# A change to a kernel

A Trainium2 kernel in raw Bass for eight cores. Each change is traced through the code before it is run; then its result is given, and at the end why.

## The inputs

From the reference program:

~~~python
kernel_name = 'mk_macaron_d1_jaxref_1024_c2f859'
def setup_inputs(seed: int = 0):
    np.random.seed(seed)
    _w = jnp.asarray
    def _L0_attn_setup():
        import jax, jax.numpy as jnp
        import numpy as np
        D_MODEL = 1024
        key = jax.random.key(seed)
        kx, kq, kk, kv = jax.random.split(key, 4)
        B, T, D = (4, 2048, D_MODEL)
        bound = np.sqrt(6.0 / D) / np.sqrt(3.0)
        x = jax.random.normal(kx, (B, T, D), dtype=jnp.float32)
        w_q = jax.random.uniform(kq, (D, D), jnp.float32, -bound, bound)
        w_k = jax.random.uniform(kk, (D, D), jnp.float32, -bound, bound)
        w_v = jax.random.uniform(kv, (D, D), jnp.float32, -bound, bound)
        return {'x': x, 'w_q': w_q, 'w_k': w_k, 'w_v': w_v}
    _L0_attn_in = _L0_attn_setup()
    def _L0_ffn_setup():
        import jax, jax.numpy as jnp
        import numpy as np
        EPS = 1e-05
        def _quantize(W):
            gamma = jnp.mean(jnp.abs(W))
            return jnp.clip(jnp.round(W / (gamma + EPS)), -1.0, 1.0)
        key = jax.random.key(seed)
        k_x, k_w1, k_b1, k_w2, k_b2 = jax.random.split(key, 5)
        n_embd = 1024
        d_ff = 4 * n_embd
        B, S = (4, 4096)
        bound1 = 1.0 / np.sqrt(n_embd)
        bound2 = 1.0 / np.sqrt(d_ff)
        x = jax.random.normal(k_x, (B, S, n_embd), dtype=jnp.float32)
        W1 = jax.random.uniform(k_w1, (d_ff, n_embd), jnp.float32, -bound1, bound1)
        b1 = jax.random.uniform(k_b1, (d_ff,), jnp.float32, -bound1, bound1)
        W2 = jax.random.uniform(k_w2, (n_embd, d_ff), jnp.float32, -bound2, bound2)
        b2 = jax.random.uniform(k_b2, (n_embd,), jnp.float32, -bound2, bound2)
        return {'x': x, 'W1': W1, 'b1': b1, 'W2': W2, 'b2': b2}
    _L0_ffn_in = _L0_ffn_setup()
    _d = {
        "L0_attn_x": _L0_attn_in["x"],
        "L0_attn_w_q": _L0_attn_in["w_q"],
        "L0_attn_w_k": _L0_attn_in["w_k"],
        "L0_attn_w_v": _L0_attn_in["w_v"],
        "L0_ffn_W1": _L0_ffn_in["W1"],
        "L0_ffn_b1": _L0_ffn_in["b1"],
        "L0_ffn_W2": _L0_ffn_in["W2"],
        "L0_ffn_b2": _L0_ffn_in["b2"],
    }
    _x0 = _d["L0_attn_x"]
    _d["L0_attn_x"] = jax.random.normal(jax.random.fold_in(jax.random.key(seed), 1), (16, 2048, 1024), dtype=_x0.dtype)
    del _x0
    return _d
~~~

## The kernel

This version passes the check below. Parts that the changes do not touch are left out, as marked.

~~~python
import numpy as np
import ml_dtypes
from contextlib import ExitStack
import concourse.bass as bass
import concourse.mybir as mybir
from concourse.bass_utils import run_bass_kernel_spmd
F32 = mybir.dt.float32
BF16 = mybir.dt.bfloat16
F16 = mybir.dt.float16
FP8 = mybir.dt.float8e4
ALU = mybir.AluOpType
ACTF = mybir.ActivationFunctionType
AX = mybir.AxisListType.X
D = 1024
DC = D // 128
T = 2048
NSEQ = 2
F = 4096
FC = F // 128
FS = F // 512
UT = 4
UPS = T // (UT * 128)
NU = NSEQ * UPS
EPS_LN = 1e-5
EPS_Q = 1e-5
N_CORES = 8
ORDER = [("FA", 0), ("AT", 0)]
for _c in range(NU - 1):
    ORDER += [("FA", _c + 1), ("FB", _c), ("AT", _c + 1)]
ORDER += [("FB", NU - 1)]
QUERIES = "Q0 Q1 Q2 Q3 Q4 Q5 Q6 Q7 A0 V0 S0 A1 "
ENTRY, ENTRIES = {}, []
for _kind, _c in ORDER:
    if (_kind, _c) not in (("FA", 0), ("AT", 0)):
        ENTRY[_kind, _c] = len(ENTRIES)
        ENTRIES += [("V", 0), ("V", 1)] if _kind == "AT" else [("P", _n) for _n in range(7)]
STEPS = (
    QUERIES + "S1 S2 S3 B0 V1 V2 A2 B1 V3 V4 A3 B2 V5 T0 B3 V6 T1 V7 O0 R0 T2 O1 T3 O2 X0 O3",
    QUERIES + "S1 B0 A2 V1 B1 V2 S2 A3 V3 B2 S3 V4 V5 B3 V6 T0 V7 T1 O0 R0 T2 O1 T3 O2 X0 O3",
    QUERIES + "B0 A2 V1 B1 S1 V2 A3 V3 B2 S2 V4 V5 B3 S3 V6 T0 V7 T1 R0 O0 T2 O1 T3 O2 X0 O3",
    QUERIES + "B0 A2 V1 B1 V2 S1 V3 A3 V4 B2 S2 V5 V6 B3 S3 T0 V7 T1 R0 O0 T2 O1 T3 O2 X0 O3",
)
FIRST = ("Q0 Q1 Q2 Q3 Q4 A0 Q5 B0 Q6 A1 Q7 V0 S0 S1 S2 S3 B1 V1 V2 A2 B2 V3 V4 A3 B3 V5 T0 V6 T1 V7 "
         "R0 O0 T2 O1 T3 O2 X0 O3")
LAST = ("Q0 Q1 Q2 Q3 Q4 Q5 Q6 Q7 V0 S0 V1 V2 S1 V3 V4 S2 V5 V6 S3 T0 V7 T1 "
        "O0 A0 T2 B0 O1 A1 P0 T3 B1 O2 A2 P1 B2 O3 A3 B3 P2 P3 X0")
FREED = [0, 1, 2, 3, 11] + list(range(4, 11))
SLOT = [13, 14, 15, 12] + FREED
W1_SLOT = {j: FREED[j // 4 * 3 + j % 4 - 1] for j in range(16) if j % 4}
MAGIC = 1.5 * 2 ** 23
SUM_ORDER = [5, 6, 7, 0, 1, 2, 3, 4]
SUM_SLOT = [SUM_ORDER[k % 3] % 3 for k in range(6)]
DVE_SUMS = (3, 7, 11, 14)
PRODUCTS = ("A11", "S1", "A12", "S2", "S3", "A22", "S4")
BANK = {"A11": ("A", (0, 2)), "S1": ("Y", (0, 1)), "A12": ("A", (1, 3)), "S2": ("A", (0, 2)),
        "S3": ("A", (0, 2)), "A22": ("A", (0, 2)), "S4": ("Y", (0, 1))}
BLOCK = {"A11": (0, 0), "S1": (1, 1), "A12": (0, 0), "S2": (0, 1), "S3": (1, 1), "A22": (1, 0), "S4": (0, 1)}
OPENS = ("A11", "S1", "A12")
A_USES, Y_USES = (4, 1, 4, 1), (2, 2)
SEQ = [("P1", 0), ("P2", 0), ("P2", 1), ("P6", 0), ("P5", 0), ("P7", 0)]
for _q in range(1, FS):
    SEQ += [("P1", _q)] + ([("P2", _q + 1)] if _q + 1 < FS else [])
    SEQ += [("P4", _q - 1), ("P6", _q), ("P3", _q - 1), ("P5", _q), ("P7", _q)]
SEQ += [("F", 0), ("P4", FS - 1), ("P3", FS - 1)]
PIECES = (("P1",), ("P2",), ("P6", "P5", "P7"), ("P3", "P4"))
PIECE_END = {"P1": 0, "P2": 1, "P7": 2, "P3": 3}
W1_AT = {"P1": 0, "P2": 1, "P6": 2, "P5": 3, "P7": 4, "P3": 5, "P4": 6}
BLOCKS = [({"P1": "C11", "P7": "C22", "P3": "C12"}[n], q) for n, q in SEQ if n in ("P1", "P7", "P3")]
H_HALF = 1 + max(k for k, (n, q) in enumerate(BLOCKS) if q < FS // 2)
LN_AT = {}
for _i in range(4):
    _k = BLOCKS.index(("C11", 2 * _i))
    LN_AT[_k] = ("first", _i)
    LN_AT[_k + 1 if _i else _k] = ("second", _i) if _i else ("both", _i)
    LN_AT[_k + 3] = ("norm", _i)
    LN_AT[_k + 4] = ("turn", _i)
PASSES = 2 * NU - 1
class Ring:
    def __init__(self, n):
        self.c = [0] * n
        self.p = 0
    def take(self):
        b = self.p
        self.p = (b + 1) % len(self.c)
        self.c[b] += 1
        return b, self.c[b]
    def again(self, b):
        self.c[b] += 1
        return self.c[b]
    def skip(self, m):
        for _ in range(m):
            self.take()
    def more(self, uses):
        for b, n in enumerate(uses):
            self.c[b] += n
    def used(self, b):
        return self.c[b]
def products(A, Y):
    at = {}
    for q in range(FS):
        for n in ("P1", "P6", "P7", "P4"):
            at[n, q] = (q % 2, A.again(q % 2))
        at["P2", q] = (2 + q % 2, A.again(2 + q % 2))
        for n in ("P5", "P3"):
            at[n, q] = (q % 2, Y.again(q % 2))
    return at
def build_program():
    nc = bass.Bass("TRN2", target_bir_lowering=False, dynamic_dma_scratch_size=2048)
    x = nc.dram_tensor("x", [NSEQ * T, D], F32, kind="ExternalInput").ap()
    w1t = nc.dram_tensor("w1t", [16, 128, 2048], F32, kind="ExternalInput").ap()
    w2t = nc.dram_tensor("w2t", [16, 128, 2048], F32, kind="ExternalInput").ap()
    wqT = nc.dram_tensor("wqT", [128, DC, D], F32, kind="ExternalInput").ap()
    wkT = nc.dram_tensor("wkT", [2, 128, DC, 512], F32, kind="ExternalInput").ap()
    wv = nc.dram_tensor("wv", [2, 128, DC, 512], F32, kind="ExternalInput").ap()
    b1r = nc.dram_tensor("b1r", [128, FC], F32, kind="ExternalInput").ap()
    b2r = nc.dram_tensor("b2r", [128, D], F32, kind="ExternalInput").ap()
    idm = nc.dram_tensor("id128", [128, 128], BF16, kind="ExternalInput").ap()
    onesf = nc.dram_tensor("onesf", [128, 128], F32, kind="ExternalInput").ap()
    mask = nc.dram_tensor("mask", [128, 128], BF16, kind="ExternalInput").ap()
    out = nc.dram_tensor("out", [NSEQ * T, D], F32, kind="ExternalOutput").ap()
    w1b = nc.dram_tensor("w1b", [FS, 128, 4096], FP8, kind="Internal").ap()
    w1q = nc.dram_tensor("w1q", [FS, 128, 4096], FP8, kind="Internal").ap()
    lnx = nc.dram_tensor("lnx", [3 * NU, 16, 32, 4, 256], F16, kind="Internal").ap()
    lnk = nc.dram_tensor("lnk", [3 * NU, 16, 32, 4, 256], BF16, kind="Internal").ap()
    w2s = nc.dram_tensor("w2s", [7, 128, 16 * 512], FP8, kind="Internal").ap()
    wv_d = nc.dram_tensor("wv_d", [2, 128, DC, 512], BF16, kind="Internal").ap()
    ctx = ExitStack()
    def SB(name, shape, dt):
        return ctx.enter_context(nc.sbuf_tensor(name, shape, dt))
    big = SB("big", [128, 16 * 2048], F32)
    big_bf = big.bitcast(BF16)
    big_h = big.bitcast(F16)
    big_f8 = big.bitcast(FP8)
    def slot(s):
        return big[:, s * 2048:(s + 1) * 2048]
    def w_slot(mat, j):
        if mat == 0 and j % 4 == 0:
            return hb_f[:, j // 4 * 2048:(j // 4 + 1) * 2048]
        return slot(SLOT[j] if mat == 1 else W1_SLOT[j])
    def w_sem(mat, j):
        if mat == 0 and j % 4 == 0:
            return dF[17 + j // 4], 16
        if mat == 0:
            return dF[W1_SLOT[j]], 16
        return dF[SLOT[j]], 32 if j >= 4 else 16
    V0, K0, AV0, XB0, X1 = 0, 4 * 4096, 8 * 4096, 10 * 4096, 11 * 2048
    def V_(j, lo, hi):
        return big_bf[:, V0 + j * D + lo:V0 + j * D + hi]
    def K_(ci, lo, hi):
        return big_bf[:, K0 + ci * T + lo:K0 + ci * T + hi]
    def AV_(h, ci, lo, hi):
        o = AV0 + h * 4096 + ci * 512
        return big_bf[:, o + lo:o + hi]
    rg = SB("rg", [128, 20480], FP8)
    rg_h = rg.bitcast(F16)
    tsum = rg_h[:, 0:3072].rearrange("p (k e) -> p k e", k=3)
    def W1S_(s, fh):
        o = 8192 + s * 4096 + fh * 2048
        return rg[:, o:o + 2048]
    def W1_(s):
        return rg[:, 8192 + s * 4096:8192 + (s + 1) * 4096]
    def W1P_(parity):
        o = 6144 + (1 - parity) * 7168
        return rg[:, o:o + 7168]
    def W2Q_(s):
        return rg[:, 0:8192] if s == 0 else big_f8[:, (12 + s) * 8192:(13 + s) * 8192]
    def W2_(fc, k):
        o = k * 4096 + fc % 8 * 512
        return W2Q_(fc // 8)[:, o:o + 512]
    WQT = big_bf[:, V0:V0 + 8192].rearrange("p (c d) -> p c d", c=DC)
    WKT = [big_bf[:, V0 + 8192 + hf * 4096:V0 + 8192 + (hf + 1) * 4096].rearrange("p (c d) -> p c d", c=DC)
           for hf in range(2)]
    def W2S_(r, fc):
        o = (13 + r) * 8192 + fc * 512
        return big_f8[:, o:o + 512]
    def WV_(c, h, ci):
        if c == 0:
            o = V0 + (1 + h) * 4096
        else:
            o = (13 + (ENTRY["AT", c] + h) % 3) * 4096
        return big_bf[:, o + ci * 512:o + (ci + 1) * 512]
    spare = big_f8[:, 2 * K0:2 * K0 + 2 * DC * T].rearrange("p (c b) -> p c b", c=DC)[:, :, 1024:3072]
    tb2 = [big_f8[:, 80 * 1024:88 * 1024].rearrange("p (c b) -> p c b", c=4), spare[:, 0:4]]
    def RL_(k):
        if k < 6:
            return W1_(SUM_SLOT[k]).rearrange("p (f b) -> p f b", f=2)
        return spare[:, 2 * k - 8:2 * k - 6]
    def W2B_(j, k, piece):
        return W2Q_(2 * j + piece)[:, k * 4096:(k + 1) * 4096]
    x03 = SB("x03", [128, 4 * D], F32)
    def X_(c, i):
        if c % 2 == 0:
            return x03[:, i * D:(i + 1) * D]
        return big[:, X1 + i * D:X1 + (i + 1) * D]
    hb = SB("hb", [128, FC * 512], BF16)
    hb_f = hb.bitcast(F32)
    hb_t = hb[:, :].rearrange("p (f t) -> p f t", f=FC)
    def tile(pair, i):
        return pair + 2 * (1 - i)
    def A_(i, j, pair):
        t = tile(pair, i)
        return hb_t[:, j * 16:(j + 1) * 16, t * 128:(t + 1) * 128]
    s3 = SB("s3", [128, 2, 16, 128], BF16)
    tb = s3.bitcast(FP8).reshape([128, 2, 4096])
    part = s3.bitcast(F32).reshape([128, 4, 2, 256])
    id_h = part.bitcast(F16).reshape([128, 4096])[:, 0:128]
    P1_PART, P7_PART = part[:, 0], part[:, 1]
    def P6_PART(q):
        return part[:, 2 + q % 2]
    def h_(fc, lo, hi):
        return hb[:, fc * 512 + lo:fc * 512 + hi]
    def hq_(q, fh, th):
        o = (4 * q + 2 * fh) * 512
        return hb[:, o:o + 1024].rearrange("p (s t) -> p s t", s=2)[:, :, th * 256:(th + 1) * 256]
    def Q_(co, lo, hi):
        return hb[:, co * 512 + lo:co * 512 + hi]
    def P_(i, lo, hi):
        return hb[:, 4096 + i * 2048 + lo:4096 + i * 2048 + hi]
    def PT_(i, lo, hi):
        return hb[:, 12288 + i % 2 * 2048 + lo:12288 + i % 2 * 2048 + hi]
# ... lines 221 to 225 left out
    XT = (xa, big_h[:, XB0:XB0 + 4096])
    def sum_buffer(k):
        if k % 4 < 2:
            return tb[:, k % 4]
        return xa_f8[:, (k % 4 - 2) * 4096:(k % 4 - 1) * 4096]
    def xt_(kind, th, d):
        v = XT[kind == "FB"].rearrange("p (b c i) -> p b c i", c=DC, i=32)
        return v[:, th * 8:(th + 1) * 8, d * 4:(d + 1) * 4, :]
    def ts_(k):
        return tsum[:, k].rearrange("p (b c i) -> p b c i", c=4, i=32)
# ... lines 236 to 257 left out
    def PS(name):
        return ctx.enter_context(nc.psum_tensor(name, [128, 512], F32))
# ... lines 260 to 265 left out
    def SEM(name):
        return ctx.enter_context(nc.semaphore(name))
# ... lines 268 to 314 left out
    def place(c):
        return c % UPS
    def x_sem(c, i):
        return (c % 2) * 4 + i
# ... lines 319 to 338 left out
        return at
    LN = ln_index()
    def steps(c):
        text = FIRST if c == 0 else STEPS[place(c)] if c + 1 < NU else LAST
        return [(w[0], int(w[1])) for w in text.split()]
    def next_norm(c):
        return ("LN1", c + 1) if c + 1 < NU else ("LN3", c)
    def pass_of(kind, c):
        return [k for k in ORDER if k[0] != "AT"].index((kind, c)) - 1
    def tile_of(which, c, i):
        return LN[which, c] - 2 * UT + i
    def wait_turned(e, which, c):
        u = LN[which, c] // 4
        e.wait_ge(dT[u % 2], 64 * (u // 2))
    def sync_prog(e):
        A, Y = Ring(4), Ring(2)
        def load_x(c, i):
            e.dma_start(out=X_(c, i), in_=x[(c * UT + i) * 128:(c * UT + i + 1) * 128, :]
                        ).then_inc(dX[x_sem(c, i)], 16)
        def ln_write(which, c, i):
            n = tile_of(which, c, i)
            src, dst = (ym, lnk) if which == "LN2" else (ym_h, lnx)
            e.wait_ge(v_tr, n + 1)
            e.dma_start(out=dst[n // 4, (n % 4) * 4:(n % 4 + 1) * 4].rearrange("a j q e -> (a j) (q e)"),
                        in_=src[:, :]).then_inc(dWr, 16)
        def ln_read(which, c):
            n = tile_of(which, c, 0)
            if which == "LN2":
                src = lnk[n // 4]
                dst = xa_bf
            else:
                src = lnx[n // 4]
                dst = XT[which == "LN3"]
            e.wait_ge(dWr, 16 * (n + UT))
            for q in range(4):
                e.dma_start(out=dst[32 * q:32 * q + 32, 0:4096].rearrange("j (a e) -> j a e", a=16),
                            in_=src[:, :, q, :].rearrange("a j e -> j a e")).then_inc(dT[n // 4 % 2], 16)
        def sides_out(n, at):
            e.wait_ge(g_t, 8 * (n + 1))
            e.dma_start(out=w2s[PRODUCTS.index(at)].rearrange("p (c b) -> p c b", c=4), in_=tb2[n % 2]
                        ).then_inc(dTB[n % 2], 16)
        def load_w2(k, s):
            e.dma_start(out=slot(s), in_=w2t[k]).then_inc(dF[s], 16)
        def start():
            for j in range(16):
                if j == 6:
                    for i in range(UT):
                        load_x(0, i)
                    e.dma_start(out=b2h[:], in_=b2r).then_inc(dB2, 16)
                e.dma_start(out=w_slot(0, j), in_=w1t[j]).then_inc(w_sem(0, j)[0], 16)
            for k in range(4):
                load_w2(k, SLOT[k])
            k = 4
            for j in range(16):
                e.wait_ge(s_q, j + 1)
                if j % 4:
                    load_w2(k, SLOT[k])
                    k += 1
                for fs in {15: (FS - 3, FS - 2, FS - 1)}.get(j, (j // 2,) if j % 2 and j // 2 < FS - 3 else ()):
                    e.dma_start(out=w1b[fs], in_=W1_(fs % 3)).then_inc(dS1[fs % 3], 16)
            def reload(k):
                fs = SUM_ORDER[k]
                e.wait_ge(dS1[fs % 3], 16 * len([f for f in range(FS) if f % 3 == fs % 3]))
                e.dma_start(out=RL_(k), in_=w1b[fs].rearrange("p (f b) -> p f b", f=2)).then_inc(dRL[k - 3], 16)
            def sums_out(k):
                e.wait_ge(v_w1, 4 * (k + 1))
                e.dma_start(out=w1q[SUM_ORDER[k]], in_=sum_buffer(k)).then_inc(dTS[k % 4], 16)
            sums_out(0)
            reload(3)
            sums_out(1)
            reload(4)
            e.wait_ge(s_q, 16 + 9)
            for i in range(UT):
                load_x(1, i)
            sums_out(2)
            reload(5)
            e.wait_ge(s_q, 32)
            reload(6)
            reload(7)
            for j, k, at in ((0, 0, "A11"), (1, 0, "A12"), (1, 1, "S4")):
                for piece in range(2):
                    e.dma_start(out=w2s[PRODUCTS.index(at), :, piece * 4096:(piece + 1) * 4096],
                                in_=W2B_(j, k, piece)).then_inc(dB, 16)
            sides_out(0, "S3")
            sums_out(3)
            sides_out(1, "S1")
            for k in range(4, FS):
                sums_out(k)
            for i in range(4):
                e.wait_ge(dTS[i], 16 * FS // 4)
            for g in range(4):
                load_w1(0, g)
        def load_entry(n):
            if n >= len(ENTRIES):
                return
            what, k = ENTRIES[n]
            s = 13 + n % 3
            if what == "P":
                e.dma_start(out=big_f8[:, s * 8192:(s + 1) * 8192], in_=w2s[k]).then_inc(dW2[n % 3], 16)
            else:
                e.dma_start(out=big_bf[:, s * 4096:(s + 1) * 4096], in_=wv_d[k].rearrange("p c d -> p (c d)")
                            ).then_inc(dW2[n % 3], 16)
        def load_w1(n, g):
            fs, to, sem = n % FS, W1P_(n % 2), dW1[n % 2][g]
            if g < 2:
                e.dma_start(out=to[:, g * 1024:(g + 1) * 1024], in_=w1b[fs, :, g * 1024:(g + 1) * 1024]
                            ).then_inc(sem, 16)
            elif g == 2:
                e.dma_start(out=to[:, 2048:5120], in_=w1q[fs, :, 0:3072]).then_inc(sem, 16)
            else:
                e.dma_start(out=to[:, 5120:6144], in_=w1q[fs, :, 3072:4096]).then_inc(sem, 16)
                e.dma_start(out=to[:, 6144:7168], in_=w1b[fs, :, 3072:4096]).then_inc(sem, 16)
        def hooks(kind, c):
            if kind == "FA":
                return ("LN3", c - 1) if c > 0 else None
            return ("LN2", c + 1) if c + 1 < NU else None
        def first_loads():
            e.wait_ge(dB, 96)
            e.wait_ge(g_t, 16)
            for g in range(4):
                load_w1(1, g)
            sides_out(3, "A22")
        def ffn1(kind, c):
            if kind == "FA" and c == 0:
                A.skip(FC)
                return
            at = products(A, Y)
            norm = hooks(kind, c)
            for name, q in SEQ:
                n = pass_of(kind, c) * FS + q + 2
                if name in PIECE_END:
                    b, u = at[name, q]
                    e.wait_ge(fullY[b] if name == "P3" else fullA[b], u)
                    if n < PASSES * FS:
                        load_w1(n, PIECE_END[name])
                if norm and name == "P7" and q % 2 == 1:
                    ln_write(*norm, q // 2)
                if pass_of(kind, c) == 0 and name == "P3" and 1 <= q <= 3:
                    for i in range(2):
                        e.wait_ge(dTB[i], 32)
                    load_entry(q - 1)
        def attention(c):
            which, cc = next_norm(c)
            for kind, n in steps(c):
                if kind == "Q":
                    A.take()
                elif kind == "V":
                    b, u = Y.take()
                    if n % 4 == 3 and c > 0 and (n == 3 or c + 1 == NU):
                        e.wait_ge(fullY[b], u)
                        load_entry(ENTRY["AT", c] + n // 4 + 3)
                    elif n == 7:
                        last = b, u
                elif kind == "B" and c + 1 < NU:
                    ln_write(which, cc, n)
                    if c == 0 and n == 1:
                        sides_out(2, "S2")
                elif kind == "R":
                    ln_read(which, cc)
                    if c == 0:
                        first_loads()
                    else:
                        e.wait_ge(fullY[last[0]], last[1])
                        load_entry(ENTRY["AT", c] + 4)
                elif kind == "S":
                    A.skip(place(c) + 1)
                elif kind == "O":
                    (A, Y)[n % 2].skip(2)
        def ffn2(kind, c):
            if kind == "FA" and c == 0:
                A.skip(4)
                Y.skip(2)
                return
            def store(i, free, b, u):
                e.wait_ge(free[b], u)
                e.dma_start(out=out[(c * UT + i) * 128:(c * UT + i + 1) * 128, :], in_=X_(c, i)
                            ).then_inc(dO[x_sem(c, i)], 16)
            for q, name in enumerate(PRODUCTS):
                ring, full, free = {"A": (A, fullA, freeA), "Y": (Y, fullY, freeY)}[BANK[name][0]]
                (b0, b1) = BANK[name][1]
                u0 = ring.again(b0)
                u1 = ring.again(b1)
                e.wait_ge(full[b1], u1)
                if kind == "FA" or name not in ("A22", "S4"):
                    load_entry(ENTRY[kind, c] + q + 3)
                if q == 0 and hooks(kind, c):
                    ln_read(*hooks(kind, c))
                if kind == "FB" and name == "A22":
                    store(tile(0, 1), free, b0, u0)
                    store(tile(1, 1), free, b1, u1)
                    load_entry(ENTRY[kind, c] + q + 3)
                if kind == "FB" and name == "S4":
                    store(tile(0, 0), free, b0, u0)
                    store(tile(1, 0), free, b1, u1)
                    if c + 2 < NU:
                        for i in range(UT):
                            e.wait_ge(dO[x_sem(c, i)], 16 * (c // 2 + 1))
                            load_x(c + 2, i)
                    load_entry(ENTRY[kind, c] + q + 3)
        start()
        Y.skip(2)
        for kind, c in ORDER:
            if kind == "AT":
                attention(c)
            else:
                ffn1(kind, c)
                ffn2(kind, c)
                if kind == "FA" and c == 0:
                    A.skip(20)
        for i in range(8):
            e.wait_ge(dO[i], 16 * (NU // 2))
    def tensor_prog(e):
        A, Y, R = Ring(4), Ring(2), Ring(2)
        state = {"ff2": 0, "keys": [], "rows": [], "last": []}
        def open_bank(ring, free):
            b, u = ring.take()
            if u > 1:
                e.wait_ge(free[b], u - 1)
            return b, u
        def flipped(which, i, ps, idm):
            n = LN[which, 0] + i
            src = [(xm, ym), (xm_h, ym_h)][which == "LN1"][n % 2]
            e.wait_ge(v_xm, n + 1)
            for ci in range(DC):
                m = e.transpose(ps[:, ci * 128:(ci + 1) * 128], src[:, ci * 128:(ci + 1) * 128], idm)
            return m
        def first_rows():
            e.wait_ge(v_id, 1)
            for i in range(UT):
                b, u = open_bank(R, freeT)
                state["rows"].append((b, u))
                flipped("LN1", i, pTh[b], id_h).then_inc(fullT[b], 1)
        def last_rows(i):
            b, u = open_bank(R, freeT)
            src = (xm_h, ym_h)[i % 2]
            state["last"].append((b, u))
            e.wait_ge(v_id, 2)
            e.wait_ge(v_xm, LN["LN3", NU - 1] + i + 1)
            for ci in range(DC):
                m = e.transpose(pTh[b][:, ci * 128:(ci + 1) * 128], src[:, ci * 128:(ci + 1) * 128], id_last)
            m.then_inc(fullT[b], 1)
        def first_keys(i):
            b, u = open_bank(A, freeA)
            state["keys"].append((b, u))
            flipped("LN2", i, pAb[b], id_sb[:]).then_inc(fullA[b], 1)
        def transposed(which, c):
            if (which, c) == ("LN3", NU - 1):
                for b, u in state["last"]:
                    e.wait_ge(freeT[b], u)
                return
            wait_turned(e, which, c)
        def wide(ps, w):
            return ps[:, 0:w].rearrange("p (b i) -> p b i", i=32)
        def gamma(mat):
            b, u = open_bank(Y, freeY)
            if mat == 0:
                e.wait_ge(s_abs, 16)
            else:
                e.wait_ge(s_abs, 32 - len(DVE_SUMS))
                e.wait_ge(v_abs, len(DVE_SUMS))
            e.matmul(pY[b][:, 0:16], ones_sb[:], gp[:, mat, :], start=True, stop=True
                     ).then_inc(fullY[b], 1)
        def product_a():
            e.wait_ge(dQ, 16)
            state["a"] = []
            for n in range(16):
                kb, hf = n % DC, n // DC
                if kb == 0:
                    e.wait_ge(dK[hf], 16)
                if n == 5:
                    first_keys(UT - 1)
# ... lines 610 to 630 left out
        def product1(name, q, at, kind, c):
# ... lines 632 to 634 left out
            x, need = {"P1": (xt_(kind, 0, 0), 0), "P2": (xt_(kind, 0, 1), 0), "P6": (ts_(1), 2),
                       "P5": (ts_(0), 1), "P7": (xt_(kind, 1, 0), 3), "P3": (xt_(kind, 1, 1), 0),
                       "P4": (ts_(2), 4)}[name]
            if q == 0 and need:
                e.wait_ge(v_t, 4 * pass_of(kind, c) + need)
# ... lines 640 to 651 left out
        def ffn1(kind, c):
# ... lines 653 to 657 left out
            for name, q in SEQ:
                if name == "F":
                    for p in (FS // 2 - 2, FS // 2 - 1):
                        b, u = at["P4", p]
                        e.wait_ge(freeA[b], u)
                    e.wait_ge(v_h, 3 * FS * pass_of(kind, c) + H_HALF)
# ... lines 664 to 666 left out
        def h_ready(fc):
            if fc >= FC - 4:
                e.wait_ge(freeA[fc % 4], state["h"][fc % 4])
        def ffn2(kind, c):
            if kind == "FA" and c == 0:
                state["h"] = [A.used(b) for b in range(4)]
                banks = []
                for i in range(UT):
                    ring, free, full, ps = ((A, freeA, fullA, pA), (A, freeA, fullA, pA),
                                            (Y, freeY, fullY, pY), (R, freeT, fullT, pT))[i]
                    for dh in range(2):
                        b, u = open_bank(ring, free)
                        banks.append((ps[b], full[b]))
                order = [(fc, i) for fc in range(FC // 2) for i in range(UT)]
                order += [(fc, i) for i in range(UT) for fc in range(FC // 2, FC)]
                for fc, i in order:
                    if fc % 2 == 0 and i == 0:
                        e.wait_ge(s_q, 16 + fc // 2 + 1)
                    if i == 0:
                        h_ready(fc)
                    for dh in range(2):
                        ps, full = banks[2 * i + dh]
                        m = e.matmul(ps[:], h_(fc, i * 128, (i + 1) * 128),
                                     W2_(fc, dh),
                                     start=(fc == 0), stop=(fc == FC - 1))
                        if fc == FC - 1:
                            m.then_inc(full, 1)
                    if fc == FC - 1 and i > 0:
                        first_keys(i - 1)
                return
            for q in range(7):
                for pair in range(2):
                    if (q, pair) != (0, 0):
                        product2(kind, c, q, pair)
            state["ff2"] += 1
# ... lines 702 to 729 left out
            def queries(co):
                if co % 4 == 0 and c == 0:
                    for b, u in state["a"][co // 4 * DC + 4:(co // 4 + 1) * DC]:
                        e.wait_ge(freeA[b], u)
                b, u = open_bank(A, freeA)
                for ci in range(DC):
                    m = e.matmul(pA[b][:], AV_(co // 4, ci, co % 4 * 128, (co % 4 + 1) * 128),
                                 K_(ci, col, col + 512), start=(ci == 0), stop=(ci == DC - 1))
                m.then_inc(fullA[b], 1)
                exp_at["Q", co] = (b, u)
# ... lines 740 to 767 left out
            def p_transposes(i):
                nj = p * 4 + i + 1
                for j0 in range(0, nj, 8):
                    b, u = open_bank(R, freeT)
                    for j in range(j0, min(j0 + 8, nj)):
                        if j % 4 == 0:
                            eb, eu = exp_at[i, j // 4]
                            e.wait_ge(freeA[eb], eu)
                        m = e.transpose(pTb[b][:, (j - j0) * 128:(j - j0 + 1) * 128],
                                        P_(i, j * 128, (j + 1) * 128), id_sb[:])
                    m.then_inc(fullT[b], 1)
                    pt_at[i, j0 // 8] = (b, u)
# ... lines 780 to 825 left out
    def vector_prog(e):
        A, Y, R = Ring(4), Ring(2), Ring(2)
# ... lines 828 to 841 left out
        def stats_second(which, c, i):
            n = LN[which, c] + i
            e.bn_stats(st[:, n % 2, 6:12], X_(c, i)[:, 512:1024]).then_inc(v_bn, 1)
            e.wait_ge(v_bn, n + 1)
            e.bn_aggr(mv[:, n % 4, :], st[:, n % 2, :]).then_inc(v_st, 1)
        def stats(which, c, i):
            stats_first(which, c, i)
            stats_second(which, c, i)
        def norm(which, c, i):
            scaled(which, c, i)
            turn(which, c, i)
        def scaled(which, c, i):
            n = LN[which, c] + i
# ... lines 855 to 867 left out
            e.tensor_scalar(flat[:, :], X_(c, i), mv[:, n % 4, 0:1], rstd[:, n % 4:n % 4 + 1],
                            ALU.subtract, ALU.mult).then_inc(v_xm, 1)
        def turn(which, c, i):
            n = LN[which, c] + i
            flat, turned = (xm, ym) if which == "LN2" else (xm_h, ym_h)
            e.wait_ge(v_xm, n + 1)
            if n > 2 * UT:
                e.wait_ge(dWr, 16 * (n - 2 * UT))
            e.transpose(turned[:, :].rearrange("p (q b i) -> p q b i", q=4, b=DC),
                        flat[:, :].rearrange("p (b q j) -> p q b j", b=DC, q=4)).then_inc(v_tr, 1)
# ... lines 878 to 893 left out
        def key_tiles(c):
            wait_turned(e, "LN2", c)
            keys = big_bf[:, K0:K0 + DC * T].rearrange("p (c t) -> p c t", c=DC)
            for i in range(UT):
                o = place(c) * 512 + i * 128
                e.tensor_copy(keys[:, :, o:o + 128].rearrange("p c (b i) -> p b c i", i=32),
                              xa_bf[:, i * 1024:(i + 1) * 1024].rearrange("p (b c i) -> p b c i", c=DC, i=32)
                              ).then_inc(v_k, 1)
        def first_keys(i):
            b, u = A.take()
            keys = big_bf[:, K0:K0 + DC * T].rearrange("p (c t) -> p c t", c=DC)
            e.wait_ge(fullA[b], u)
            e.tensor_copy(keys[:, :, i * 128:(i + 1) * 128], pAb[b][:, :].rearrange("p (c t) -> p c t", c=DC)
                          ).then_inc(freeA[b], 1)
        def last_rows(i):
            b, u = R.take()
            e.wait_ge(fullT[b], u)
            e.tensor_copy(XT[1][:, i * 1024:(i + 1) * 1024].rearrange("p (b c i) -> p c b i", c=DC, i=32),
                          pTh[b][:, :].rearrange("p (c b i) -> p c b i", c=DC, i=32)).then_inc(freeT[b], 1)
            state["last"].append((b, u))
# ... lines 914 to 916 left out
            def rows(i):
                b, u = R.take()
                e.wait_ge(fullT[b], u)
                e.tensor_copy(xa[:, i * 1024:(i + 1) * 1024].rearrange("p (b c i) -> p c b i", c=DC, i=32),
                              pTh[b][:, :].rearrange("p (c b i) -> p c b i", c=DC, i=32)).then_inc(freeT[b], 1)
# ... lines 922 to 931 left out
        def scale(mat):
            b, u = Y.take()
            e.wait_ge(fullY[b], u)
            e.reduce_sum(gs[:, mat:mat + 1], pY[b][:, 0:16], axis=AX).then_inc(freeY[b], 1)
            e.wait_ge(freeY[b], u)
            e.tensor_scalar(gm[:, mat:mat + 1], gs[:, mat:mat + 1], 1.0 / (D * F), EPS_Q,
                            ALU.mult, ALU.add).then_inc(v_thr, 1)
            e.wait_ge(v_thr, 2 * mat + 1)
            e.reciprocal(inv[:, mat:mat + 1], gm[:, mat:mat + 1]).then_inc(v_thr, 1)
            e.wait_ge(v_thr, 2 * mat + 2)
        def rounded(mat, j):
            e.tensor_scalar(w_slot(mat, j), w_slot(mat, j), inv[:, mat:mat + 1], MAGIC,
                            ALU.mult, ALU.add).then_inc(v_rnd, 1)
# ... lines 945 to 959 left out
        def sum_abs(k):
            sem, count = w_sem(1, k)
            e.wait_ge(sem, count)
            e.reduce_sum(gp[:, 1, k:k + 1], w_slot(1, k), axis=AX, apply_absolute_value=True
                         ).then_inc(v_abs, 1)
        def ffn1(kind, c):
# ... lines 966 to 994 left out
            def block(name, q, extra, f_half, t_half, ready):
# ... lines 996 to 1000 left out
                e.wait_ge(freeA[xb], xu)
                h = hq_(q, f_half, t_half)
                e.tensor_tensor(h, ps[b][:].rearrange("p (s t) -> p s t", s=2), extra, ALU.add
                                ).then_inc(free[b], 1)
# ... lines 1005 to 1007 left out
            for k, (name, q) in enumerate(BLOCKS):
                if name == "C11":
                    block("P2", q, P1_PART, 0, 0, "P1")
                elif name == "C22":
                    block("P5", q, P7_PART, 1, 1, "P7")
                else:
                    block("P3", q, P6_PART(q), 0, 1, "P6")
                if hooks and k in LN_AT:
                    what, i = LN_AT[k]
                    {"first": stats_first, "second": stats_second, "both": stats, "norm": scaled, "turn": turn
                     }[what](which, cc, i)
            e.wait_ge(v_h, done)
# ... lines 1020 to 1051 left out
            def add(name, pair):
                i, k = BLOCK[name]
                ring, free, full, ps = {"A": (A, freeA, fullA, pA), "Y": (Y, freeY, fullY, pY)}[BANK[name][0]]
                b = BANK[name][1][pair]
                u = ring.again(b)
                if (pair, i, k) in last:
                    f, fb, fu = last[pair, i, k]
                    e.wait_ge(f[fb], fu)
                e.wait_ge(full[b], u)
                xt = X_(c, tile(pair, i))[:, k * 512:(k + 1) * 512]
                e.scalar_tensor_tensor(xt, ps[b][:], 0.5, xt, ALU.mult, ALU.add).then_inc(free[b], 1)
                last[pair, i, k] = (free, b, u)
# ... lines 1064 to 1096 left out
        def attention(c):
# ... lines 1098 to 1100 left out
            def queries(co):
                b, u = A.take()
                e.wait_ge(fullA[b], u)
                e.tensor_copy(Q_(co, 0, 512), pA[b][:]).then_inc(freeA[b], 1)
# ... lines 1105 to 1118 left out
            def probabilities(i):
                nj = p * 4 + i + 1
                if i >= 2:
                    for full, b, u in banks["O", i - 2]:
                        e.wait_ge(full[b], u)
                for j0 in range(0, nj, 8):
                    b, u = R.take()
                    w = min(8, nj - j0) * 128
                    e.wait_ge(fullT[b], u)
                    e.tensor_copy(PT_(i, j0 * 128, j0 * 128 + w), pTb[b][:, 0:w]).then_inc(freeT[b], 1)
# ... lines 1129 to 1132 left out
                if r >= UT:
                    e.wait_ge(v_ri, r - UT + 1)
                e.reduce_sum(rsum[:, i:i + 1], rs[:, i, 0:p + 1], axis=AX).then_inc(v_rs, 1)
                e.wait_ge(v_rs, r + 1)
                e.reciprocal(ri[:, i:i + 1], rsum[:, i:i + 1]).then_inc(v_ri, 1)
                e.wait_ge(v_ri, r + 1)
                ring, free, full, ps = ((A, freeA, fullA, pA), (Y, freeY, fullY, pY))[i % 2]
                banks["O", i] = []
                marks = []
                for dh in range(2):
                    b, u = ring.take()
                    e.wait_ge(full[b], u)
                    banks["O", i].append((full, b, u))
                    xt = X_(c, i)[:, dh * 512:(dh + 1) * 512]
                    e.scalar_tensor_tensor(xt, ps[b][:], ri[:, i:i + 1], xt, ALU.mult, ALU.add
                                           ).then_inc(free[b], 1)
                    marks.append((free, b, u))
                state["y_of"][c, i] = marks
            if c + 1 == NU:
                e.tensor_copy(id_last, id_sb[:]).then_inc(v_id, 1)
            for kind, n in steps(c):
                if kind == "Q":
                    queries(n)
                elif kind == "V":
                    Y.skip(1)
                elif kind == "S":
                    maxima(n)
                elif kind == "T":
                    probabilities(n)
                elif kind == "O":
                    outputs(n)
                elif kind == "A":
                    stats(which, cc, n)
                elif kind == "B" and c + 1 < NU:
                    norm(which, cc, n)
                elif kind == "B":
                    scaled(which, cc, n)
                elif kind == "P":
                    last_rows(n)
                elif kind == "X":
                    operand_sums("FA" if c + 1 < NU else "FB", cc)
        first_rows()
        scale(0)
        for kind, c in ORDER:
            if kind == "AT":
                attention(c)
            else:
                ffn1(kind, c)
                ffn2(kind, c)
    def b2_index(kind, c, i):
        seq = [("FA", 0)]
        for k, cc in ORDER:
            if k == "AT" and cc + 1 < NU:
                seq.append(("FA", cc + 1))
            if k == "FA" and cc > 0:
                seq.append(("FB", cc - 1))
        seq.append(("FB", NU - 1))
        return seq.index((kind, c)) * UT + i + 1
    def scalar_prog(e):
        A, Y = Ring(4), Ring(2)
        state = {"abs": 0, "rows": 0}
        def inv_std(which, c, i):
            n = LN[which, c] + i
            e.wait_ge(v_st, n + 1)
            if n >= 4:
                e.wait_ge(s_rs, n - 3)
            e.activation(lnv[:, n % 4:n % 4 + 1], mv[:, n % 4, 1:2], ACTF.Ln, bias=eps_ap
                         ).then_inc(s_ln, 1)
            e.wait_ge(s_ln, n + 1)
            e.activation(rstd[:, n % 4:n % 4 + 1], lnv[:, n % 4:n % 4 + 1], ACTF.Exp, scale=-0.5
                         ).then_inc(s_rs, 1)
        def sum_abs(mat, j):
            sem, count = w_sem(mat, j)
            e.wait_ge(sem, count)
            if state["abs"] > 0:
                e.wait_ge(s_abs, state["abs"])
            e.activation(junk, w_slot(mat, j), ACTF.Abs, accum_out=gp[:, mat, j:j + 1]).then_inc(s_abs, 1)
            state["abs"] += 1
        def quantize(mat, j):
            e.wait_ge(v_rnd, 16 * mat + j + 1)
            if mat == 0:
                src = w_slot(mat, j)
                fs = j // 2
                dst = W1S_(fs % 3, j % 2)
                if fs >= 3:
                    e.wait_ge(fullA[3], fs - 2)
                    e.wait_ge(dS1[fs % 3], 16 * (fs // 3))
            else:
                src = w_slot(mat, j).rearrange("p (f k d) -> p f k d", f=2, k=2)
                dst = W2Q_(j // 4).rearrange("p (k f d) -> p f k d", k=2, f=8)[:, j % 4 * 2:j % 4 * 2 + 2]
                if j >= 4:
                    e.wait_ge(s_q, 16 + j - 3)
            e.activation(dst, src, ACTF.Sign, bias=mag_ap, saturate=False).then_inc(s_q, 1)
        def ffn1(kind, c):
            if kind == "FA":
                which, cc = "LN3", c - 1
                hooks = c > 0
            else:
                which, cc = "LN2", c + 1
                hooks = c + 1 < NU
            if kind == "FA" and c == 0:
                for j in range(16 + 3):
                    if j < 16:
                        quantize(0, j)
                    if j >= 3 and j - 3 not in DVE_SUMS:
                        sum_abs(1, j - 3)
                A.skip(FC)
                return
            at = products(A, Y)
            def kept(name, q, dst, f_half, func):
                b, u = at[name, q]
                e.wait_ge(fullA[b], u)
                for s in range(2):
                    fc = 4 * q + 2 * f_half + s
                    m = e.activation(dst[:, s], pA[b][:, s * 256:(s + 1) * 256], func, bias=b1_sb[:, fc:fc + 1])
                m.then_inc(freeA[b], 1)
            if pass_of(kind, c) == 0:
                for i in range(4):
                    e.wait_ge(dTS[i], 16 * FS // 4)
            for name, q in SEQ:
                if name == "P1":
                    if q > 0:
                        b, u = at["P2", q - 1]
                        e.wait_ge(freeA[b], u)
                    kept("P1", q, P1_PART, 0, ACTF.Identity)
                elif name == "P6":
                    if q > 1:
                        b, u = at["P3", q - 2]
                        e.wait_ge(freeY[b], u)
                    kept("P6", q, P6_PART(q), 0, ACTF.Identity)
                elif name == "P7":
                    if q > 0:
                        b, u = at["P5", q - 1]
                        e.wait_ge(freeY[b], u)
                    kept("P7", q, P7_PART, 1, ACTF.Identity)
                    if hooks and q % 2 == 0:
                        inv_std(which, cc, q // 2)
                elif name == "P4":
                    kept("P4", q, hq_(q, 1, 0), 1, ACTF.Relu)
        def ffn2(kind, c):
            if kind == "FA" and c == 0:
                for j in range(16):
                    quantize(1, j)
                Y.skip(1)
                for i in range(UT):
                    inv_std("LN2", 0, i)
                A.skip(4)
                Y.skip(2)
                return
            A.more(A_USES)
            Y.more(Y_USES)
        def attention(c):
            p = place(c)
            which, cc = next_norm(c)
            def exponentials(i):
                r = state["rows"]
                state["rows"] += 1
                e.wait_ge(v_ng, r + 1)
                for ch in range(p + 1):
                    b, u = A.take()
                    w = 512 if ch < p else (i + 1) * 128
                    e.activation(P_(i, ch * 512, ch * 512 + w), pA[b][:, 0:w], ACTF.Exp,
                                 bias=negb[:, i:i + 1], accum_out=rs[:, i, ch:ch + 1]
                                 ).then_inc(freeA[b], 1)
            def values(n):
                b, u = Y.take()
                e.wait_ge(fullY[b], u)
                e.copy(V_(p * 4 + n % 4, n // 4 * 512, (n // 4 + 1) * 512), pY[b][:]).then_inc(freeY[b], 1)
            for kind, n in steps(c):
                if kind == "Q":
                    A.take()
                elif kind == "V":
                    values(n)
                elif kind == "S":
                    exponentials(n)
                elif kind == "O":
                    (A, Y)[n % 2].skip(2)
                elif kind == "A":
                    inv_std(which, cc, n)
        def product_a():
            A.skip(UT - 1)
            for n in range(16):
                kb, hf = n % DC, n // DC
                if n == 5:
                    A.skip(1)
                b, u = A.take()
                e.wait_ge(fullA[b], u)
                e.activation(AV_(hf, kb, 0, 512), pA[b][:], ACTF.Copy, scale=1.0 / 32.0
                             ).then_inc(freeA[b], 1)
            e.wait_ge(dGV, 32)
            for h in range(2):
                e.dma_start(out=big_bf[:, V0 + (1 + h) * 4096:V0 + (2 + h) * 4096],
                            in_=wv_d[h].rearrange("p c d -> p (c d)")).then_inc(dAV[h], 16)
        for dst, src in ((id_sb, idm), (mask_sb, mask), (ones_sb, onesf), (b1_sb, b1r)):
            e.dma_start(out=dst[:], in_=src).then_inc(dC, 16)
        e.wait_ge(g_h, 1)
        for j in range(16):
            sum_abs(0, j)
            if j >= 6 and j < 6 + UT:
                inv_std("LN1", 0, j - 6)
        Y.skip(1)
        for kind, c in ORDER:
            if kind == "AT":
                attention(c)
            else:
                ffn1(kind, c)
                ffn2(kind, c)
                if kind == "FA" and c == 0:
                    product_a()
    def gpsimd_prog(e):
        def side(block, piece):
            v = W2B_(*block, piece // 4).rearrange("p (c b) -> p c b", c=4)
            return v[:, piece % 4:piece % 4 + 1, :]
        def add_b2(which, c):
            for i in range(UT):
                e.wait_ge(v_xm, LN[which, c] + i + 1)
                e.tensor_tensor(X_(c, i), X_(c, i), b2h[:], ALU.add).then_inc(g_b2, 1)
        e.memset(mag_t[:], -MAGIC)
        e.memset(eps_t[:], EPS_LN).then_inc(g_h, 1)
        e.wait_ge(dB2, 16)
        e.tensor_scalar(b2h[:], b2h[:], 0.5, None, ALU.mult).then_inc(g_h, 1)
        e.wait_ge(g_h, 2)
        add_b2("LN1", 0)
        e.wait_ge(dF[SLOT[15]], 32)
        for dh in range(2):
            e.dma_start(out=wv_d[dh], in_=wv[dh]).then_inc(dGV, 16)
        e.wait_ge(s_q, 16 + 6)
        e.dma_start(out=WQT, in_=wqT).then_inc(dQ, 16)
        for hf in range(2):
            e.wait_ge(s_q, 16 + 7 + hf)
            e.dma_start(out=WKT[hf], in_=wkT[hf]).then_inc(dK[hf], 16)
        e.wait_ge(s_q, 32)
        for n, (plus, minus) in enumerate((((1, 1), (0, 1)), ((0, 1), (0, 0)), ((1, 1), None), ((1, 0), None))):
            if n == 2:
                e.wait_ge(v_w1, 4 * FS)
            if n >= 2:
                e.wait_ge(dTB[n % 2], 16)
            for piece in range(8):
                at = slice(piece // 2, piece // 2 + 1), slice(piece % 2 * 1024, piece % 2 * 1024 + 1024)
                if minus:
                    x1 = side(minus, piece)
                else:
                    e.wait_ge(g_t, 8 * (n - 1) + piece + 1)
                    x1 = tb2[1 - n % 2][:, at[0], at[1]]
                e.tensor_tensor(tb2[n % 2][:, at[0], at[1]], side(plus, piece), x1, ALU.subtract, saturate=False
                                ).then_inc(g_t, 1)
        for kind, c in ORDER:
            if kind == "AT" and c + 1 < NU:
                add_b2("LN1", c + 1)
            elif kind == "AT":
                add_b2("LN3", c)
            elif kind == "FA" and c > 0:
                add_b2("LN3", c - 1)
    g_h = SEM("g_h")
    eps_t = SB("eps_t", [128, 1], F32)
    eps_ap = eps_t[:]
    mag_t = SB("mag_t", [128, 1], F32)
    mag_ap = mag_t[:]
    with nc.Block() as block:
        block.sync(sync_prog)
        block.gpsimd(gpsimd_prog)
        block.vector(vector_prog)
        block.scalar(scalar_prog)
        block.tensor(tensor_prog)
    ctx.close()
    return nc
def make_in_maps(L0_attn_x, L0_attn_w_q, L0_attn_w_k, L0_attn_w_v,
                 L0_ffn_W1, L0_ffn_b1, L0_ffn_W2, L0_ffn_b2, n_cores=N_CORES):
    xfull = np.asarray(L0_attn_x, np.float32)
    shared = {
        "w1t": np.ascontiguousarray(np.asarray(L0_ffn_W1, np.float32).T
                                    .reshape(DC, 128, 16, 256).transpose(2, 1, 0, 3).reshape(16, 128, 2048)),
        "w2t": np.ascontiguousarray(np.asarray(L0_ffn_W2, np.float32).T
                                    .reshape(16, 2, 128, D).transpose(0, 2, 1, 3).reshape(16, 128, 2048)),
# ... lines 1407 to 1422 left out
def kernel(L0_attn_x, L0_attn_w_q, L0_attn_w_k, L0_attn_w_v,
           L0_ffn_W1, L0_ffn_b1, L0_ffn_W2, L0_ffn_b2):
    nc = build_program()
    in_maps = make_in_maps(L0_attn_x, L0_attn_w_q, L0_attn_w_k, L0_attn_w_v,
                           L0_ffn_W1, L0_ffn_b1, L0_ffn_W2, L0_ffn_b2)
    res = run_bass_kernel_spmd(nc, in_maps, core_ids=list(range(N_CORES)))
    outs = [np.asarray(r["out"]) for r in res.results]
    return np.concatenate(outs, axis=0).reshape(16, 2048, 1024)
~~~

## The check

Each version is built for the chip and then run in the instruction-level simulator with its race detector on. The run must end, and the outputs must be finite and agree with the reference within bounds. A version can fail by a data race, a semaphore race, a deadlock, NaN or inf, wrong values, a read of memory that it has not written, or a refusal by the build. The simulator fills memory that was never written with NaN and refuses most reads of bytes that still belong to an earlier tile.

## Change 1, to the kernel above

~~~diff
--- before.py
+++ after.py
@@ -72,8 +72,8 @@
     _k = BLOCKS.index(("C11", 2 * _i))
     LN_AT[_k] = ("first", _i)
     LN_AT[_k + 1 if _i else _k] = ("second", _i) if _i else ("both", _i)
-    LN_AT[_k + 3] = ("norm", _i)
-    LN_AT[_k + 4] = ("turn", _i)
+    LN_AT[_k + 4] = ("norm", _i)
+    LN_AT[_k + 5] = ("turn", _i)
 PASSES = 2 * NU - 1
 class Ring:
     def __init__(self, n):
@@ -471,7 +471,7 @@
                     e.wait_ge(fullY[b] if name == "P3" else fullA[b], u)
                     if n < PASSES * FS:
                         load_w1(n, PIECE_END[name])
-                if norm and name == "P7" and q % 2 == 1:
+                if norm and name == "P4" and q % 2 == 1:
                     ln_write(*norm, q // 2)
                 if pass_of(kind, c) == 0 and name == "P3" and 1 <= q <= 3:
                     for i in range(2):
@@ -1265,10 +1265,10 @@
                         b, u = at["P5", q - 1]
                         e.wait_ge(freeY[b], u)
                     kept("P7", q, P7_PART, 1, ACTF.Identity)
+                elif name == "P4":
+                    kept("P4", q, hq_(q, 1, 0), 1, ACTF.Relu)
                     if hooks and q % 2 == 0:
                         inv_std(which, cc, q // 2)
-                elif name == "P4":
-                    kept("P4", q, hq_(q, 1, 0), 1, ACTF.Relu)
         def ffn2(kind, c):
             if kind == "FA" and c == 0:
                 for j in range(16):
~~~

### Trace

1. Hunks.
 - `LN_AT`: the "norm" key moves from `_k + 3` to `_k + 4`, and "turn" from `_k + 4` to `_k + 5`. VectorE's `scaled` and `turn` calls in `ffn1` follow these keys (`xm_h`/`xm`, `ym_h`/`ym`, `v_xm`, `v_tr`).
 - SyncE `ffn1`: `ln_write` for odd q moves from "P7" to "P4" (`v_tr`, `dWr`, `lnx`/`lnk`).
 - ScalarE `ffn1`: `inv_std` for even q moves from after P7's `kept` to after P4's `kept` (`v_st`, `s_ln`, `s_rs`, `lnv`, `rstd`).

2. `BLOCKS` by hand. `SEQ` is P1 0, P2 0, P2 1, P6 0, P5 0, P7 0, then for each q: P1 q, P2 q+1, P4 q-1, P6 q, P3 q-1, P5 q, P7 q. At the end come F, P4 7, P3 7. Keeping P1, P7 and P3 gives index 0 C11 0, 1 C22 0, 2 C11 1, 3 C12 0, 4 C22 1, 5 C11 2, 6 C12 1, 7 C22 2, and so on. For q ≥ 1, C11 q stands at 3q-1, C12 q-1 at 3q, C22 q at 3q+1. The last is 23.

3. `LN_AT` by hand, `_k` = 0, 5, 11, 17.
 - i=0: key 0 "first", overwritten with "both"; key 4 norm 0; key 5 turn 0.
 - i=1: key 5 "first" 1, key 6 second, key 9 norm, key 10 turn.
 - i=2: 11, 12, 15, 16. i=3: 17, 18, 21, 22.
 Does any key collide? Key 5 does: `LN_AT[_k] = ("first", _i)` at i=1 replaces `("turn", 0)`. Before the change turn 0 sat at key 4, which nothing else used. The i=0 entry is special because C11 0 to C11 2 is 5 blocks, while later gaps are 6. So turn 0 is never issued in any hooked `ffn1`.

4. What needs turn 0? In `turn` the transpose carries `.then_inc(v_tr, 1)`. The first hooked pass is FA 1, with `which, cc` = LN3, 0. Let t be `tile_of("LN3", 0, 0)`; if the LN indices are consecutive in use order, LN1 0 and LN2 0 take 0 to 7, LN1 1 takes 8 to 11 and LN3 0 starts at 12, so t = 4. `ln_index` is partly left out, but the argument uses only consecutive numbering. Attention 0 turned the four LN1 1 tiles through `norm`, leaving `v_tr` = 4 and `dWr` = 64.

5. SyncE in FA 1 at P4 1 calls `ln_write` for i=0: `e.wait_ge(v_tr, n + 1)` with n=4 asks for 5. VectorE's next increment can only be turn 1 at block 10. Could turn 1 release it, giving stale data instead of a stop? In `turn`, n = 13, so `if n > 2 * UT: e.wait_ge(dWr, 16 * (n - 2 * UT))` asks for 80. Only `ln_write` increments `dWr`, and it stands at 64 until tile 4's write, which waits for `v_tr` ≥ 5. VectorE waits for SyncE and SyncE waits for VectorE. No other printed line increments either semaphore.

6. Does VectorE reach block 10 at all? SyncE is blocked at P4 1 and has issued P7 1's piece 2 for q=3 and P3 0's piece 3 for q=2. Later pieces never come. Products up to P7 3 seem to have their pieces, though `product1` and `block` are partly left out. If an earlier weight wait stops TensorE instead, VectorE stops sooner; in both cases `v_tr` stays at 4. The hang does not depend on which.

7. The moved ScalarE call: does P4's `inv_std` come in time? P4 0 comes in iteration q=1, before P6 1. It waits for `v_st` from block 0, whose products do not depend on it. P4 2 comes in iteration 3; second 1 is at block 6, from iteration 2. Norm 1 is at block 9, later. This closes: each `inv_std` has its statistics made earlier and feeds a later norm.

8. The moved SyncE call alone: had turn 0 survived at block 5 (C11 2), P4 1 in iteration 2 would meet it, since that block needs P1 2 and P2 2, both issued before. The later writes at P4 3, 5, 7 face turns at 10, 16, 22, that is, C22 3, C22 5, C22 7. P4 3 stands in iteration 4, after C22 3's products; P4 7 is after P7 7. These placements are consistent, so the collision at key 5 is the fault.

9. Could another failure come first? Up to FA 1 no changed line acts: FA 0 does not use `LN_AT` for hooks (`c > 0`). In FA 1, scaled 0 writes `flat` and no turn reads it; scaled 1 on the same engine overwrites it, if its unseen waits let it. No unturned tile is stored, because the store is the blocked wait. The stop is certain on every schedule, so a deadlock in FA 1 is forecast.

Verdict before the run: it deadlocks (chance of passing: 2 in 100).

### Result

The version deadlocked.

~~~text
DeadlockException: Deadlock detected!
simulate(): machine quiescent with 5 timeline(s) still parked — deadlock:
  Core 0: DVE waits for an instruction of its own.
  Core 0: DVE is stuck at I-2567 (EventSemaphore, just before kernel.py:868): v_tr (Sem175) is 4 and must be >= 5. DVE I-2576 (StreamTranspose, kernel.py:876) would add 1, but comes 9 instructions after this wait, on the same engine; 65 more instructions would add to it.
  Core 0: ACT is stuck at I-7485 (EventSemaphore, just before kernel.py:1247): fullA1 (Sem101) is 25 and must be >= 26. PE I-11184 (Matmult, kernel.py:647) would add 1, but comes 9 instructions after I-11175, where PE is stuck; 287 more instructions would add to it.
  Core 0: PE is stuck at I-11175 (EventSemaphore, just before kernel.py:647): dW11_3 (Sem162) is 32 and must be >= 64. SP I-206 (DMACopy, kernel.py:449) would add 16, but comes 3 instructions after I-203, where SP is stuck; 117 more instructions would add to it.
  Core 0: PL is stuck at I-1962 (EventSemaphore, just before kernel.py:1349): v_xm (Sem207) is 13 and must be >= 14. DVE I-2568 (TensorScalarPtr, kernel.py:868) would add 1, but comes 1 instruction after I-2567, where DVE is stuck; 82 more instructions would add to it.
  Core 0: SP is stuck at I-203 (EventSemaphore, just before kernel.py:362): v_tr (Sem175) is 4 and must be >= 5. DVE I-2576 (StreamTranspose, kernel.py:876) would add 1, but comes 9 instructions after I-2567, where DVE is stuck; 65 more instructions would add to it.
~~~

## Trying a fix

Steps 3 and 5 found it: key 5 loses turn 0, so `v_tr` stays at 4 while SP I-203 needs 5. DVE parks at I-2567 before line 868, ahead of step 5's `dWr` wait. Starting later statistics one block later frees key 5 and keeps the shift.

~~~diff
--- before.py
+++ after.py
@@ -71,6 +71,6 @@
 for _i in range(4):
     _k = BLOCKS.index(("C11", 2 * _i))
-    LN_AT[_k] = ("first", _i)
-    LN_AT[_k + 1 if _i else _k] = ("second", _i) if _i else ("both", _i)
+    LN_AT[_k + 1 if _i else _k] = ("first", _i)
+    LN_AT[_k + 2 if _i else _k] = ("second", _i) if _i else ("both", _i)
     LN_AT[_k + 4] = ("norm", _i)
     LN_AT[_k + 5] = ("turn", _i)
~~~

The keys become 0, 4, 5; 6, 7, 9, 10; 12, 13, 15, 16; 18, 19, 21, 22, all distinct and below 24. Second statistics land at C22 of q = 2, 4, 6, before the ScalarE reads after P4 of the same q, and norms follow at the next C12 block. The remaining risk is a left-out wait in `stats_first` or `scaled`, but tile order and counts are unchanged. Chance of passing: 91 in 100.

The patched version passed the check.

The run passed, so the distinct keys and the moved statistics hold there; the guess about left-out waits in `stats_first` and `scaled` cost nothing. The patched version was not run on a chip. The patch cures the fault and keeps every shift of the change. It gives up one block between tiles 1 to 3's statistics and their norms. Moving only tile 1's "first" into a "both" at key 6 would also free key 5; no run tested that.

## Why change 1 failed

The rule comes from the code: `LN_AT` is a dict, and a key written twice keeps the last value, so the loop over `BLOCKS` never issues the replaced call or its `v_tr` increment. Before the change a spacing protected turn 0: it sat 4 blocks after `_k`, inside the first gap of 5. A chip would hang too, since the increment is missing from the program (not run).

The trace in hindsight. The forecast was right. Step 3 decided it: the key 5 collision, with its block indices recounted correctly.

Step 5 is false in "VectorE waits for SyncE and SyncE waits for VectorE". VectorE waits on itself: it stops in `scaled` for tile 1, at block 9, ahead of turn 1. That wait is in left-out lines; step 9 did hedge with "if its unseen waits let it", and the result settles that they do not.

Step 4's consecutive numbering was an assumption from partly unseen `ln_index`; `v_tr` 4 and `v_xm` 13 agree with it. Step 6's doubt about which weight piece stops TensorE first is settled: `dW11_3`, likely at P4 3.

To carry over. When a change shifts keys of a schedule dict filled in a loop, list the keys of every trip and look for one written twice: an unequal gap (here 5 blocks first, later 6) can overwrite an entry whose semaphore increment a wait needs, on another engine or on the same one.
